# A change to a kernel

A Trainium2 kernel in raw Bass. Each change is traced through the code before it is run; then its result is given, and at the end why.

## The inputs

From the reference program:

~~~python
kernel_name = 'mk_sandwich_d1_jaxref_r8_e04fa8'
_drawn_inputs = setup_inputs
def setup_inputs(seed: int=0):
    np.random.seed(seed)
    _w = jnp.asarray
    def _L0_attn_setup():
        import jax, jax.numpy as jnp
        import numpy as np
        DIM = 256
        HIDDEN = 256
        HEADS = 4
        HD = HIDDEN // HEADS
        EPS = 1e-06
        BATCH = 4
        SEQ = 256
        key = jax.random.key(seed)
        k0, k1, k2, k3 = jax.random.split(key, 4)
        s = 0.02
        x = jax.random.normal(k0, (BATCH, SEQ, DIM), dtype=jnp.float32)
        W_in = jax.random.normal(k1, (HIDDEN, DIM), dtype=jnp.float32) * s
        W_gate = jax.random.normal(k2, (4 * HIDDEN, HIDDEN), dtype=jnp.float32) * s
        b_gate = jnp.zeros((4 * HIDDEN,), dtype=jnp.float32)
        rms_w = jnp.ones((HD,), dtype=jnp.float32)
        W_out = jax.random.normal(k3, (DIM, HIDDEN), dtype=jnp.float32) * s
        return {'x': x, 'W_in': W_in, 'W_gate': W_gate, 'b_gate': b_gate, 'rms_w': rms_w, 'W_out': W_out}
    _L0_attn_in = _L0_attn_setup()
    def _L0_ffn_setup():
        import jax, jax.numpy as jnp
        import numpy as np
        ALPHA = 1.702
        LIMIT = 7.0
        TOP_K = 4
        B, S, H = (1, 128, 256)
        E, D = (16, 256)
        key = jax.random.key(seed)
        ks = jax.random.split(key, 7)
        s = 0.02
        return {'hidden_states': jax.random.normal(ks[0], (B, S, H), dtype=jnp.float32), 'router_weight': jax.random.normal(ks[1], (E, H), dtype=jnp.float32) * s, 'router_bias': jax.random.normal(ks[2], (E,), dtype=jnp.float32) * s, 'gate_up_proj': jax.random.normal(ks[3], (E, H, 2 * D), dtype=jnp.float32) * s, 'gate_up_proj_bias': jax.random.normal(ks[4], (E, 2 * D), dtype=jnp.float32) * s, 'down_proj': jax.random.normal(ks[5], (E, D, H), dtype=jnp.float32) * s, 'down_proj_bias': jax.random.normal(ks[6], (E, H), dtype=jnp.float32) * s}
    _L0_ffn_in = _L0_ffn_setup()
    _d = {'L0_attn_x': _L0_attn_in['x'], 'L0_attn_W_in': _L0_attn_in['W_in'], 'L0_attn_W_gate': _L0_attn_in['W_gate'], 'L0_attn_b_gate': _L0_attn_in['b_gate'], 'L0_attn_rms_w': _L0_attn_in['rms_w'], 'L0_attn_W_out': _L0_attn_in['W_out'], 'L0_ffn_router_weight': _L0_ffn_in['router_weight'], 'L0_ffn_router_bias': _L0_ffn_in['router_bias'], 'L0_ffn_gate_up_proj': _L0_ffn_in['gate_up_proj'], 'L0_ffn_gate_up_proj_bias': _L0_ffn_in['gate_up_proj_bias'], 'L0_ffn_down_proj': _L0_ffn_in['down_proj'], 'L0_ffn_down_proj_bias': _L0_ffn_in['down_proj_bias']}
    _x0 = _d['L0_attn_x']
    _d['L0_attn_x'] = jax.random.normal(jax.random.fold_in(jax.random.key(seed), 1), (16, 256, 256), dtype=_x0.dtype)
    del _x0
    return _d
def setup_inputs(seed=0):
    import zlib
    import numpy as np
    out = dict(_drawn_inputs(seed))
    spreads = {'L0_attn_b_gate': (0.0, 0.1), 'L0_attn_rms_w': (1.0, 0.2)}
    factors = {}
    for name, (base, spread) in spreads.items():
        noise = np.random.default_rng([zlib.crc32(name.encode()), seed]).standard_normal(out[name].shape)
        drawn = base * np.exp(spread * noise) if base else spread * noise
        out[name] = jnp.asarray(drawn.astype(out[name].dtype))
    for name, factor in factors.items():
        out[name] = (out[name] * factor).astype(out[name].dtype)
    return out
~~~

## The kernel

This version passes the check below. Parts that the changes do not touch are left out, as marked.

~~~python
import concourse.bass as bass
from concourse import mybir
from contextlib import ExitStack
import math
import numpy as np
P = 128
BATCH, SEQ, DIM = 16, 256, 256
TOKENS = BATCH * SEQ
HEADS, HD = 4, 64
PAIRS = 2
KT = DIM // P
BLK = 512
BT = BLK // P
NBLK = TOKENS // BLK
NTILE = TOKENS // P
GATES = 4 * DIM
CHUNKS = GATES // P
E, TOPK, FF = 16, 4, 256
ROW = DIM + 2 * E
REGION = TOKENS + P
PAD0 = E * REGION
ZROWS = TOKENS * TOPK
TILES = (ZROWS + E * (P - 1)) // P
UN = 8
YU = 12
ARENA = 15136
MU = 16
NB = 3
NX = 3
A_LAG, D_LAG = 3, 4
HELD = 12
EARLY = 64
AHEAD = 8
PADS_AT = 38
EARLY_AT = 4
COUNT_AT = 21
HEAD = 18
SOLO = 12
LATE = TILES - EARLY
SPARE = TILES - ZROWS // P
LIMIT, ALPHA = 7.0, 1.702
GLU_TOP = LIMIT * (1.0 + math.tanh(LIMIT * ALPHA / 2))
EXP_LOW = 40
LN_EPS, RMS_EPS = 1e-5, 1e-6
MAGIC = float(0x5F1FFFF9)
ROOT_A, ROOT_B = 0.375 * 0.703952253, 0.375 * 0.703952253 * 2.38924456
SUMS = 2
BATCHES = ((0, 1, 2, 3), (4, 5, 6), (7,))
PAIRED = 4
PART = 1024
PARTS_GU, PARTS_DN = E * KT * 2 * FF // PART, E * KT * DIM // PART
PARTS = PARTS_GU + PARTS_DN
GU0 = PARTS_DN + 1
SLOTS = PARTS + 2
XRING = 5
CONV_DN = ((1, 6), (1, 7), (2, 2), (2, 4), (2, 6), (3, 2), (3, 4), (3, 6))
CONV_GU = ((4, 2), (4, 4), (4, 6), (5, 2), (5, 4), (5, 6), (6, 2), (6, 4), (6, 6), (7, 2), (7, 4), (7, 6),
           (8, 0), (8, 1), (8, 2), (8, 3))
SQUARE_AT = (((0, 6), (0, 7), (0, 7), (1, 0), (1, 1), (1, 2), (1, 3), (1, 3)) + ((1, 4),) * 3
             + ((1, 5),) * 2 + ((1, 7), (2, 0)) + ((2, 4),) * 3 + ((2, 5),) * 2 + ((3, 0),) + ((3, 4),) * 3)
X_BITS, A_BITS = 11, 9
C_IDENT, C_HALF, C_IOTA, C_BASE, C_DEST, C_SEL = 0, 128, 130, 146, 162, 178
C_PAD = C_SEL + 8 * P
C_SPARE = C_PAD + 2 * E
C_LEN = C_SPARE + 2 * SPARE
DUMP0 = TOKENS
B_TRI, B_ONE = 0, 128
B_LEN = 256
def constants():
    c = np.zeros((P, C_LEN), np.float32)
    p = np.arange(P)
    c[:, C_IDENT:C_IDENT + P] = np.eye(P)
    c[:, C_HALF:C_HALF + 2] = (p[:, None] // HD) == np.arange(2)
    c[:, C_IOTA:C_IOTA + E] = np.arange(E)
    c[:, C_BASE:C_BASE + E] = np.arange(E) * REGION
    c[:, C_DEST:C_DEST + BT] = P * np.arange(BT) + p[:, None]
    for j in range(BT):
        for q in range(PAIRS):
            for half in range(2):
                lo = C_SEL + (j * PAIRS + q) * P + half * HD
                c[j * HEADS + 2 * q + half, lo:lo + HD] = 1.0
    c.view(np.int32)[:, C_PAD:C_SPARE:2] = DUMP0 + P * np.arange(E) + p[:, None]
    c.view(np.int32)[:, C_SPARE:C_LEN:2] = DUMP0 + P * (E + np.arange(SPARE)) + p[:, None]
    b = np.zeros((P, B_LEN), np.float32)
    b[:, B_TRI:B_TRI + P] = p[:, None] < p
    b[:, B_ONE:B_ONE + P] = 1.0
    return c, b
class Link:
    def __init__(self, eng, sem):
        self.eng, self.sem, self.n = eng, sem, 0
    def __call__(self, ins, apart=False):
        ins.then_inc(self.sem, 1)
        self.n += 1
        self.eng.wait_ge(self.sem, self.n)
        if apart:
            self.eng.nop(nofuse=True)
    def send(self, ins):
        ins.then_inc(self.sem, 1)
        self.n += 1
        return self.n
    def wait(self, count):
        self.eng.wait_ge(self.sem, count)
def build(nc, x, w_in, w_gate, b_gate, rms_w, w_out, w_router, b_router, w_gu, b_gu, w_dn, b_dn,
          cst, cstb, out):
    f32, bf16, f16 = mybir.dt.float32, mybir.dt.bfloat16, mybir.dt.float16
    i32, u32 = mybir.dt.int32, mybir.dt.uint32
    ALU = mybir.AluOpType
    ACT = mybir.ActivationFunctionType
    AX = mybir.AxisListType.X
    ds = bass.ds
    ctx = ExitStack()
    with ctx:
        def sb(name, shape, dt=f32):
            return ctx.enter_context(nc.sbuf_tensor(name, shape, dt))
        def sem(name):
            return ctx.enter_context(nc.semaphore(name))
        routed = nc.dram_tensor("routed", [PAD0 + SPARE * P, ROW], f32, kind="Internal").ap()
        neg_mem = nc.dram_tensor("neg_mem", [E, 2 * FF], f32, kind="Internal").ap()
        bias_mem = nc.dram_tensor("bias_mem", [E, 2 * FF], f32, kind="Internal").ap()
        routed16 = routed.bitcast(f16)
        pairs = routed.rearrange("r (c two) -> (r c) two", two=2)
        sums = [nc.dram_tensor(f"sums{a}", [TOKENS + (E + SPARE) * P, DIM], f32, kind="Internal").ap() for a in range(SUMS)]
        X = sb("X", [P, XRING * BT, DIM])
        W = sb("W", [P, SLOTS * PART])
        K = sb("K", [P, C_LEN])
        KB = sb("KB", [P, B_LEN], bf16)
        Wd = sb("Wd", [P, NTILE, E])
        x2_own = sb("x2_own", [P, PART])
        Bdn = sb("Bdn", [E, DIM])
        tab_row = [sb(f"tab_row{h}", [1, n], i32) for h, n in enumerate((EARLY, LATE))]
        tab_e = [sb(f"tab_e{h}", [1, n], i32) for h, n in enumerate((EARLY, LATE))]
        tab_m = [sb(f"tab_m{h}", [1, n], i32) for h, n in enumerate((EARLY, LATE))]
        tab_pad = sb("tab_pad", [1, E], i32)
        small = sb("small", [P, 1024])
        zero = sb("zero", [P, DIM])
        arena = sb("arena", [P, ARENA])
        PS = ctx.enter_context(nc.psum_tensor("PS", [P, 8, 512], f32))
        W16 = W[:, :].bitcast(f16)
        KBf = W[:, 0:B_LEN]
        last_rows = w_gu[P - 1:P, :].rearrange("o (e k x) -> o e k x", e=E, k=KT)[:, :, KT - 1, :]
        ident = K[:, C_IDENT:C_IDENT + P]
        triB, oneB = KB[:, B_TRI:B_TRI + P], KB[:, B_ONE:B_ONE + P]
        at = [0]
        def cut(n, parts=P):
            lo = at[0]
            at[0] += n
            assert at[0] <= ARENA
            return arena[0:parts, lo:lo + n]
        WcT = cut(KT * GATES).rearrange("p (k g) -> p k g", k=KT)
        xn = cut(BT * DIM).rearrange("p (j d) -> p j d", j=BT)
        xT = cut(KT * BLK).rearrange("p (k t) -> p k t", k=KT)
        g_i, g_c, g_f = [cut(PART).rearrange("p (k t) -> p k t", k=PAIRS) for _ in range(3)]
        cell = cut(PART).rearrange("p (k t) -> p k t", k=PAIRS)
        stage = at[0]
        g_o = [cut(PART).rearrange("p (k t) -> p k t", k=PAIRS) for _ in range(2)]
        csq = cut(PART).rearrange("p (k t) -> p k t", k=PAIRS)
        cn = hT = csq
        yn_flat = cut(PART)
        yn = yn_flat.rearrange("p (j d) -> p j d", j=BT)
        x2T = yn_flat.rearrange("p (k t) -> p k t", k=KT)
        WoT = cut(PAIRS * DIM).rearrange("p (k g) -> p k g", k=PAIRS)
        WrT = cut(KT * E).rearrange("p (k g) -> p k g", k=KT)
        rows_flat = [cut(BT * ROW) for _ in range(2)]
        rows = [r.rearrange("p (j d) -> p j d", j=BT) for r in rows_flat]
        rows16 = [r.bitcast(f16) for r in rows]
        WgT = arena[:, stage:stage + KT * GATES].rearrange("p (k g) -> p k g", k=KT)
        WiT = arena[:, stage + KT * GATES:stage + KT * GATES + KT * DIM].rearrange("p (k g) -> p k g", k=KT)
        brow, nrow = [r[0:E, 0:2 * FF] for r in rows_flat]
        x2 = x2_own[:, :].rearrange("p (j d) -> p j d", j=BT)
        junk = W16[:, GU0 * 2 * PART:GU0 * 2 * PART + PART].bitcast(bf16)
# ... lines 171 to 187 left out
        def tiny(n, dt=f32, parts=P):
            lo = sat[0]
            sat[0] += n
            assert sat[0] <= 1024
            v = small[0:parts, lo:lo + n]
            return v if dt == f32 else v.bitcast(dt)
        bG = tiny(CHUNKS)
        rmsw = tiny(1)
        r_sub = tiny(E)
# ... lines 197 to 232 left out
        before = sb("before", [P, E], bf16)
# ... lines 234 to 248 left out
        gate_mm, gate_act, f_ready = sem("gate_mm"), sem("gate_act"), sem("f_ready")
# ... lines 250 to 261 left out
        cnt_mm, cols_ready = sem("cnt_mm"), sem("cols_ready")
# ... lines 263 to 280 left out
        def steps(step):
            for s in range(NBLK + 1):
                step(s)
        def block_x(b):
            return X[:, BT * (b % XRING):BT * (b % XRING + 1), :]
        def order(n):
            return PARTS_GU + n if n < PARTS_DN else n - PARTS_DN
        def place(c):
            return c - PARTS_GU if c >= PARTS_GU else GU0 + c
        def held(table, top, eng, first, n):
            _, values = nc.values_load_multi_w_load_instructions(
                table[0:1, ds(first, n)], engines=[eng], min_val=0, max_val=top,
                skip_runtime_bounds_check_because="the table holds counts, capped at the last spare tile")
            return values
        def part(j):
            return (0, j, EARLY - j) if j < EARLY else (1, j - EARLY, TILES - j)
        def acc_bank(j):
            return j % 3 if j < HEAD else j % 2 if j < EARLY else (j - EARLY + 2) % 3
        def x2T_bank(t, k):
            return k if t < NBLK - 1 else 5 + 2 * k
        def act_bank(t):
            return 4 if t < SOLO else 4 + t % 2
        def y_bank(t):
            return 6 if t < SOLO else 6 + t % 2
        def tiles(step, eng=None, name=None):
            known = []
            for j in range(TILES + D_LAG):
                if name and j + 2 >= len(known) and len(known) < TILES:
                    h, at, left = part(len(known))
                    if at == 0:
# ... lines 311 to 316 left out
        def source(c):
            return W[:, (place(c) + 1) * PART:(place(c) + 2) * PART]
        def halves(c):
            both = W16[:, place(c) * 2 * PART:(place(c) + 1) * 2 * PART].rearrange(
                "p (e h x) -> p h e x", e=2 if c >= PARTS_GU else 1, h=2)
            return both[:, 0, :, :], both[:, 1, :, :]
        def on(s0, lag):
            return 0 <= s0 - lag < NBLK
        @block.sync
        def _(sp):
            sp.sem_inc(squared, 1)
            sp.sem_inc(y2_ready, 2)
            def load_x(b):
                sp.dma_start(block_x(b), x_v[:, BT * b:BT * (b + 1), :]).then_inc(blk_in[b], 16)
# ... lines 331 to 357 left out
            def store_x1(t):
                sp.wait_ge(r3_ready, t + 1)
                sp.dma_start(out_v[:, BT * t:BT * (t + 1), :], block_x(t)).then_inc(x1_sent, 16)
            def ring_x(b):
                store_x1(b - XRING)
                sp.wait_ge(x1_sent, 16 * (b - XRING + 1))
                sp.wait_ge(x2_ready, b - XRING + 1)
                load_x(b)
# ... lines 366 to 383 left out
            def pad(e):
                if e == 0:
                    sp.wait_ge(tab_ready, 2)
                first = held(tab_pad, E * REGION - P, mybir.EngineType.SP, e, 1)
                sp.dma_start(routed[ds(first[0], P), :], K[:, C_PAD - DIM:C_SPARE]).then_inc(pad_sent, 16)
            sp.wait_ge(gate_mm, NBLK * CHUNKS)
            rows_at, pairs_at = [], []
            for j in range(TILES):
# ... lines 392 to 421 left out
            sp.wait_ge(out_sent, 16 * (NBLK - 1))
            sp.wait_ge(last_sent, 32)
        @block.tensor
        def _(pe):
            mm = nc.tensor.matmul
            pe.wait_ge(s_gate, 16 * 2)
            for n in range(2):
                for m in range(KT):
                    for k in range(KT):
                        last = mm(PS[:, 2 * n + m, :], WiT[:, k, m * P:(m + 1) * P],
                                  WgT[:, k, n * 512:(n + 1) * 512], start=(k == 0), stop=(k == KT - 1))
                    last.then_inc(wc_mm, 1)
            def keep_busy(count, bank):
                for _ in range(count):
                    mm(PS[:, bank, 0:B_LEN], triB, KB[:, :], start=True, stop=True)
            def transposes_x(t):
                pe.wait_ge(xn_ready, t + 1)
                for k in range(KT):
                    for j in range(BT):
                        last = nc.tensor.transpose(PS[:, k, j * P:(j + 1) * P], xn[:, j, k * P:(k + 1) * P], ident)
                    last.then_inc(xT_mm, 1)
            def gates(t, c):
                if t or c >= 2:
                    pe.wait_ge(gate_act, 8 * t + (c - 1))
                for k in range(KT):
                    if c == 0:
                        pe.wait_ge(xT_ready, 2 * t + (k + 1))
                    last = mm(PS[:, 2 + c % 2, :], WcT[:, k, c * P:(c + 1) * P], xT[:, k, :],
                              start=(k == 0), stop=(k == KT - 1))
                last.then_inc(gate_mm, 1)
            def mean_square(t):
                if t < 1:
                    keep_busy(8, 6)
                pe.wait_ge(csq_ready, t + 1)
                for j in range(BT):
                    for q in range(PAIRS):
                        last = mm(PS[:, 6, HEADS * j + 2 * q:HEADS * j + 2 * q + 2], csq[:, q, j * P:(j + 1) * P],
                                  K[:, C_HALF:C_HALF + 2], start=True, stop=True)
                last.then_inc(ms_mm, 1)
            def rms_transpose(t):
                pe.wait_ge(rms_ready, t + 1)
                nc.tensor.transpose(PS[0:BT * HEADS, 6, P:2 * P], rs[:, BT:BT + BT * HEADS], ident).then_inc(rT_mm, 1)
            def rms_spread(t):
                if t:
                    pe.wait_ge(yn_ready, t)
                if t < 1:
                    keep_busy(6, 4)
                pe.wait_ge(rT_ready, t + 1)
                for q in range(PAIRS):
                    for j in range(BT):
                        lo = C_SEL + (j * PAIRS + q) * P
                        last = mm(PS[:, 4 + q, j * P:(j + 1) * P], K[0:BT * HEADS, lo:lo + P], rT,
                                  start=True, stop=True)
                last.then_inc(rb_mm, 1)
            def out_product(t):
                pe.wait_ge(h_ready, t + 1)
                for j in range(BT):
                    for q in range(PAIRS):
                        last = mm(PS[:, 4 + j // 2, (j % 2) * DIM:(j % 2 + 1) * DIM], hT[:, q, j * P:(j + 1) * P],
                                  WoT[:, q, :], start=(q == 0), stop=(q == PAIRS - 1))
                last.then_inc(y_mm, 1)
            def transposes_x2(t):
                pe.wait_ge(x2_ready, t + 1)
                for k in range(KT):
                    if t == NBLK - 1 and k:
                        pe.wait_ge(slot_ready, t)
                    for j in range(BT):
                        last = nc.tensor.transpose(PS[:, x2T_bank(t, k), j * P:(j + 1) * P], x2[:, j, k * P:(k + 1) * P], ident)
                    last.then_inc(x2T_mm, 1)
            def logits(t):
                if t:
                    pe.wait_ge(slot_ready, t)
                if t == 0:
                    pe.wait_ge(wr_ready, 2)
                    pe.wait_ge(scale_ready, 1)
                pe.wait_ge(x2T_ready, 2 * t + 2)
                for j in range(BT):
                    for k in range(KT):
                        last = mm(logit[:, j, :], x2T[:, k, j * P:(j + 1) * P], WrT[:, k, :],
                                  start=(k == 0), stop=(k == KT - 1))
                last.then_inc(log_mm, 1)
            def ranks(t):
                pe.wait_ge(chosen_ready, t + 1)
                pe.wait_ge(before_ready, t + 1)
                R = PS[:, 7, 256:256 + BT * E].rearrange("p (j e) -> p j e", e=E)
                if t == EARLY_AT:
                    mm(PS[:, 7, 448:448 + E], oneB, before[:, :], start=True, stop=False)
                    mm(PS[:, 7, 448:448 + E], oneB, chosen[:, 0, :], start=False, stop=False)
                    for j in range(1, BT):
                        mm(PS[:, 7, 448:448 + E], oneB, chosen[:, j, :], start=False, stop=(j == BT - 1))
                mm(R, triB, chosen[:, :, :], start=True, stop=False)
                mm(R, oneB, before[:, :].unsqueeze(1).to_broadcast([P, BT, E]), start=False, stop=False)
                for j in range(BT - 1):
                    last = mm(R[:, j + 1:BT, :], oneB,
                              chosen[:, j:j + 1, :].to_broadcast([P, BT - 1 - j, E]),
                              start=False, stop=(j == BT - 2))
                last.then_inc(rank_mm, 1)
            def peaks(n):
                pe.wait_ge(peak_ready, n + 1)
                nc.tensor.transpose(PS[:, 7, 320:320 + P], spread, ident).then_inc(peak_mm, 1)
            def table_rows(h):
                pe.wait_ge(cols_ready, h + 1)
                n = LATE if h else EARLY
                for i in range(2):
                    last = mm(PS[0:1, 2, P + i * P:P + i * P + n], cols[:, i:i + 1], K[:, C_IDENT:C_IDENT + n],
                              start=True, stop=True)
                last.then_inc(tab_mm, 1)
            def step(s):
                new, mid, old = on(s, 0), on(s, 1), on(s, 2)
                for c in range(CHUNKS):
                    if (s, c) == (NBLK, 2):
                        table_rows(0)
                    if c == CHUNKS - 1 and on(s, -1):
                        transposes_x(s + 1)
                    if s == 1 and new and c == 0:
                        keep_busy(6, 6)
                    if new:
                        gates(s, c)
                    if c == 1 and mid:
                        mean_square(s - 1)
                    if (s, c) in ((1, 4), (4, 0)):
                        peaks(s // 4)
                    if c == 3 and mid:
                        rms_transpose(s - 1)
                    if c == 3 and mid:
                        rms_spread(s - 1)
                    if c == 3 and old:
                        transposes_x2(s - 2)
                    if s < NBLK:
                        if c == 4 and old:
                            logits(s - 2)
                        if c == 4 and mid:
                            out_product(s - 1)
                        if c == 6 and old:
                            ranks(s - 2)
                if s == NBLK:
                    logits(NBLK - 2)
                    out_product(NBLK - 1)
            pe.wait_ge(s_const, 32)
            pe.wait_ge(s_w, 16 * 8)
            pe.wait_ge(wc_copy, 2)
            transposes_x(0)
            pe.wait_ge(kb_ready, 1)
            pe.wait_ge(wc_copy, 4)
            steps(step)
            pe.wait_ge(low_done, PARTS)
            def row_transposes(j):
                pe.wait_ge(x_in[j % UN], 16 * (j // UN + 1))
                if j >= 1:
                    pe.wait_ge(xq_ready, j)
                for k in range(2 * KT):
                    last = nc.tensor.transpose(xT16[:, k * P:(k + 1) * P], xrow[j % UN][:, k * P:(k + 1) * P], ident16[:, :])
                last.then_inc(x_mm, 1)
            def gate_up(j, e):
                acc = PS[:, acc_bank(j), :]
                pe.wait_ge(xq_ready, j + 1)
                if HEAD + 2 <= j < EARLY:
                    pe.wait_ge(act_ready, j - 1)
                w = W16[:, ds(e * (2 * PART) + GU0 * 2 * PART, 2 * PART)]
                for k in range(KT):
                    hi, lo = [w[:, h * PART + k * 2 * FF:h * PART + (k + 1) * 2 * FF] for h in range(2)]
                    mm(acc, xq[j % NX][:, k, :], hi, start=(k == 0), stop=False)
                    mm(acc, xq[j % NX][:, k, :], lo, start=False, stop=False)
                    last = mm(acc, xq[j % NX][:, KT + k, :], hi, start=False, stop=(k == KT - 1))
                last.then_inc(gu_mm, 1)
            def act_transposes(j):
                pe.wait_ge(act_ready, j + 1)
                if j == 0:
                    pe.wait_ge(yn_ready, NBLK)
                elif j <= SOLO:
                    pe.wait_ge(al_ready, j)
                elif j == SOLO + 1:
                    pe.wait_ge(x2T_ready, KT * NBLK)
                for k in range(KT):
                    last = nc.tensor.transpose(PS[:, act_bank(j), k * P:(k + 1) * P],
                                               act_[j % NB][:, k * P:(k + 1) * P], ident)
                last.then_inc(aT_mm, 1)
            def down(j, e):
                pe.wait_ge(y2_ready, j + (2 if j <= SOLO else 1))
                if j == SOLO + 1:
                    pe.wait_ge(slot_ready, NBLK)
                pe.wait_ge(ah_ready, j + 1)
                pe.wait_ge(al_ready, j + 1)
                acc = PS[:, y_bank(j), 0:DIM]
                w = W16[:, ds(e * PART, PART)]
                for k in range(KT):
                    hi, lo = [w[:, h * PART // 2 + k * DIM:h * PART // 2 + (k + 1) * DIM] for h in range(2)]
                    mm(acc, ah[j % 2][:, k, :], hi, start=(k == 0), stop=False)
                    mm(acc, ah[j % 2][:, k, :], lo, start=False, stop=False)
                    last = mm(acc, al[j % 2][:, k, :], hi, start=False, stop=(k == KT - 1))
                last.then_inc(y2_mm, 1)
            def tile_step(j, new, old):
                if j + 1 < TILES:
                    row_transposes(j + 1)
                if 0 <= j - A_LAG < TILES:
                    act_transposes(j - A_LAG)
                if j >= D_LAG:
                    down(j - D_LAG, old)
                if j < TILES:
                    gate_up(j, new)
                if j == 0:
                    ranks(NBLK - 2)
                if j == 4:
                    transposes_x2(NBLK - 1)
                if j == 6:
                    logits(NBLK - 1)
                if j == 9:
                    ranks(NBLK - 1)
                if j == COUNT_AT:
                    pe.wait_ge(before_ready, NBLK + 1)
                    mm(PS[:, 2, 0:E], oneB, before[:, :], start=True, stop=True).then_inc(cnt_mm, 1)
                if j == COUNT_AT + 3:
                    table_rows(1)
            pe.wait_ge(ident16_ready, 1)
            pe.wait_ge(gate_act, CHUNKS * NBLK)
            row_transposes(0)
            tiles(tile_step, pe, mybir.EngineType.PE)
            def transpose_weights(g):
                if g >= 2:
                    pe.wait_ge(sT_ready, g - 1)
                for u in range(BT):
                    last = nc.tensor.transpose(PS[0:E, 6 + g % 2, u * P:(u + 1) * P], Wd[:, BT * g + u, :], ident)
                last.then_inc(sT_mm, 1)
            def biases(g):
                pe.wait_ge(sT_ready, g + 1)
                if g >= 3:
                    pe.wait_ge(t_ready, g - 2)
                for u in range(BT):
                    last = mm(PS[:, 2 * (g % 3) + u // 2, (u % 2) * DIM:(u % 2 + 1) * DIM],
                              sT[g][:, u * P:(u + 1) * P], Bdn[:, :], start=True, stop=True)
                last.then_inc(bias_mm, 1)
            pe.wait_ge(y2_ready, TILES + 2)
            pe.wait_ge(s_bdn, 16)
            transpose_weights(0)
            transpose_weights(1)
            for g in range(NBLK):
                biases(g)
                if g + 2 < NBLK:
                    transpose_weights(g + 2)
        @block.scalar
        def _(act):
            def copy(o, i, **kw):
                return nc.scalar.activation(o, i, ACT.Copy, **kw)
            def evac_wc(n, m):
                act.wait_ge(wc_mm, 2 * n + m + 1)
                copy(WcT[:, m, n * 512:(n + 1) * 512], PS[:, 2 * n + m, :]).then_inc(wc_copy, 1)
            def evac_x(t):
                for k in range(KT):
                    act.wait_ge(xT_mm, 2 * t + (k + 1))
                    copy(xT[:, k, :], PS[:, k, :]).then_inc(xT_ready, 1)
            def gate_chunk(t, c):
                kind, q = c // 2, c % 2
                if c == 0 and t >= 1:
                    act.wait_ge(u_ready, t)
                if c == 2 and t >= 1:
                    act.wait_ge(cell_ready, t)
                if c == 6 and t >= 2:
                    act.wait_ge(h_ready, t - 1)
                act.wait_ge(gate_mm, 8 * t + (c + 1))
                nc.scalar.activation((g_c, g_i, g_f, g_o[t % 2])[kind][:, q, :], PS[:, 2 + c % 2, :],
                                     ACT.Exp if kind == 1 else ACT.Tanh, bias=bG[:, c:c + 1],
                                     scale=1.0 if kind < 2 else 0.5).then_inc(gate_act, 1)
                if c == 5:
                    act.wait_ge(gate_act, 8 * t + 6)
                    copy(g_f, g_f, bias=0.5, scale=0.5).then_inc(f_ready, 1)
            def norm_x(t):
                for j in range(BT):
                    n = slice(BT * t + j, BT * t + j + 1)
                    last = nc.scalar.activation(xn[:, j, :], block_x(t)[:, j, :], ACT.Identity,
                                                bias=mr1[:, n], scale=r1[:, n])
                last.then_inc(xn_ready, 1)
            def norm_x1(t):
                act.wait_ge(r3_ready, t + 1)
                if t:
                    act.wait_ge(lo_ready, t)
                for j in range(BT):
                    last = nc.scalar.activation(x2[:, j, 0:DIM - 1], block_x(t)[:, j, 0:DIM - 1],
                                                ACT.Identity, bias=mr3[:, j:j + 1], scale=rs[:, j:j + 1])
                last.then_inc(x2_ready, 1)
            def row_high(t):
                if t < 2:
                    act.wait_ge((bias_out, nrow_out)[t], 16)
                act.wait_ge(x2_ready, t + 1)
                if t >= 2:
                    for lane in range(2):
                        act.wait_ge(rows_sent[lane], 16 * (BT * TOPK // 2) * (t - 1))
                copy(rows16[t % 2][:, :, 0:DIM], x2, scale=float(2 ** X_BITS)).then_inc(hi_ready, 1)
            def square(t):
                act.wait_ge(cell_ready, t + 1)
                if t:
                    act.wait_ge(y_mm, t)
                nc.scalar.activation(csq, cell, ACT.Square).then_inc(csq_ready, 1)
            def rms_row(t):
                act.wait_ge(rT_mm, t + 1)
                copy(rT, PS[0:BT * HEADS, 6, P:2 * P]).then_inc(rT_ready, 1)
            def tanh_c(t):
                act.wait_ge(cn_ready, t + 1)
                nc.scalar.activation(cn, cn, ACT.Tanh, scale=rmsw).then_inc(tanh_ready, 1)
            def norm_y(t):
                act.wait_ge(r2_ready, t + 1)
                if t:
                    act.wait_ge(log_mm, t)
                for j in range(BT):
                    last = nc.scalar.activation(yn[:, j, :], PS[:, 4 + j // 2, (j % 2) * DIM:(j % 2 + 1) * DIM],
                                                ACT.Identity, bias=mr2[:, j:j + 1], scale=r2[:, j:j + 1])
                last.then_inc(yn_ready, 1)
            def evac_x2(t):
                for k in range(KT):
                    act.wait_ge(x2T_mm, 2 * t + (k + 1))
                    copy(x2T[:, k, :], PS[:, x2T_bank(t, k), :]).then_inc(x2T_ready, 1)
            def weights_exp(t):
                act.wait_ge(wdiff, t + 1)
                nc.scalar.activation(wexp, wexp, ACT.Exp).then_inc(wexp_ready, 1)
            def squares(n):
                c = order(n)
                if c == PARTS_GU:
                    act.wait_ge(s_down, 16 * PARTS_DN // 2)
                if c < PARTS_GU and c % 2 == 0:
                    act.wait_ge(s_moe[c // 2], 16)
                act.wait_ge(squared, n + 1)
                nc.scalar.activation(junk, source(c), ACT.Square, accum_out=ssq[:, c:c + 1]).then_inc(squared, 1)
            def high(n):
                c = order(n)
                if n == 0:
                    act.wait_ge(scale_ready, 1)
                if n == PARTS_DN:
                    act.wait_ge(scale_ready, 2)
                    act.wait_ge(bias_in, 16)
                if n:
                    act.wait_ge(low_done, n)
                hi, lo = halves(c)
                nc.scalar.activation(hi, source(c).rearrange("p (e x) -> p e x", e=2 if c >= PARTS_GU else 1), ACT.Copy,
                                     scale=w_scale[c >= PARTS_GU]).then_inc(high_done, 1)
            def weight_work(s, c):
                for n, at in enumerate(SQUARE_AT):
                    if at == (s, c):
                        squares(n)
                for n, at in enumerate(CONV_DN + CONV_GU):
                    if at == (s, c):
                        high(n)
            def step(s):
                new, mid, old = on(s, 0), on(s, 1), on(s, 2)
                for c in range(CHUNKS):
                    if c == 4 and old:
                        evac_x2(s - 2)
                    if c == 4 and mid:
                        tanh_c(s - 1)
                    if c == 0 and mid:
                        square(s - 1)
                    if c == CHUNKS - 1 and on(s, -1):
                        act.wait_ge(gate_mm, 8 * s + 8)
                        evac_x(s + 1)
                    if new:
                        gate_chunk(s, c)
                    if c == CHUNKS - 1 and mid:
                        norm_y(s - 1)
                    if c == CHUNKS - 1 and old:
                        row_high(s - 2)
                    if c == 1 and on(s, -1):
                        act.wait_ge(r1_ready, (1, 2, 3, 3, 3, 4, 5, 6)[s + 1])
                        norm_x(s + 1)
                    if c == 3 and mid:
                        rms_row(s - 1)
                    if c == 3 and old:
                        norm_x1(s - 2)
                    if c == 5 and old:
                        weights_exp(s - 2)
                    weight_work(s, c)
            def next_to_last():
                s = NBLK
                square(s - 1)
                weight_work(s, 0)
                rms_row(s - 1)
                norm_x1(s - 2)
                weight_work(s, 1)
                tanh_c(s - 1)
                evac_x2(s - 2)
                weight_work(s, 2)
                row_high(s - 2)
                weight_work(s, 3)
            evac_wc(0, 0)
            act.wait_ge(r1_ready, 1)
            norm_x(0)
            evac_wc(0, 1)
            evac_wc(1, 0)
            evac_wc(1, 1)
            evac_x(0)
            act.wait_ge(half_b, 1)
            for s in range(NBLK):
                step(s)
            next_to_last()
            def evac_row(j):
                act.wait_ge(x_mm, j + 1)
                if j >= NX:
                    act.wait_ge(gu_mm, j + 1 - NX)
                copy(xq[j % NX].rearrange("p k t -> p (k t)"), xT16).then_inc(xq_ready, 1)
            def tile_step(j):
                if j + 1 < TILES:
                    evac_row(j + 1)
                if 0 <= j - A_LAG < TILES:
                    t = j - A_LAG
                    act.wait_ge(aT_mm, t + 1)
                    copy(ah[t % 2], PS[:, act_bank(t), 0:FF].rearrange("p (k t) -> p k t", k=KT),
                         scale=act_scale).then_inc(ah_ready, 1)
                if j >= D_LAG:
                    t = j - D_LAG
                    u = t % YU
                    act.wait_ge(meta_in[t % MU], 16 * (t // MU + 1))
                    if t >= YU:
                        act.wait_ge(y_sent[u], 16 * (t // YU))
                    act.wait_ge(y2_mm, t + 1)
                    copy(yb[u], PS[:, y_bank(t), 0:DIM], scale=wgt[t % MU]).then_inc(y2_ready, 1)
                if j < TILES:
                    act.wait_ge(gu_mm, j + 1)
                    nc.scalar.activation(sg[j % NB], PS[:, acc_bank(j), 0:FF], ACT.Tanh, scale=tanh_scale).then_inc(sg_ready, 1)
                if j == 0:
                    norm_y(NBLK - 1)
                if j == 3:
                    norm_x1(NBLK - 1)
                if j == 5:
                    evac_x2(NBLK - 1)
                if j == 7:
                    row_high(NBLK - 1)
                if j == 8:
                    weights_exp(NBLK - 1)
            evac_row(0)
            weights_exp(NBLK - 2)
            tiles(tile_step)
            def evac_weights(g):
                act.wait_ge(sT_mm, g + 1)
                copy(sT[g], PS[0:E, 6 + g % 2, :]).then_inc(sT_ready, 1)
            def batch_of(g):
                b = [g in groups for groups in BATCHES].index(True)
                return b, BT * (g - BATCHES[b][0])
            def shift_last(g):
                b, m = batch_of(g)
                act.wait_ge(rz_ready, b + 1)
                for u in range(BT):
                    nc.scalar.activation(block_x(g)[:, u, :], block_x(g)[:, u, :], ACT.Identity,
                                         bias=mr4[b % 2][:, m + u:m + u + 1]).then_inc(shift_ready, 1)
            def norm_z(g):
                b, m = batch_of(g)
                act.wait_ge(rz_ready, b + 1)
                n = b % 2
                for u in range(BT):
                    last = nc.scalar.activation(z[g][:, u, :], z[g][:, u, :], ACT.Identity,
                                                bias=mr4[n][:, m + u:m + u + 1], scale=r4[n][:, m + u:m + u + 1])
                last.then_inc(yz_ready, 1)
            for g in range(4):
                evac_weights(g)
            for g in range(NBLK - 1):
                if g + 4 < NBLK:
                    evac_weights(g + 4)
                norm_z(g)
            shift_last(NBLK - 1)
        @block.gpsimd
        def _(pool):
            def wait(s, n):
                pool.wait_ge(s, n)
                if not isinstance(n, int):
                    pool.nop(nofuse=True)
# ... lines 883 to 904 left out
            def late_row(n):
                t, jk = divmod(BT * TOPK * (NBLK - 2) + AHEAD + n, BT * TOPK)
                if jk == 0:
                    pool.wait_ge(slot_ready, t + 1)
                    pool.wait_ge(lo_ready, t + 1)
                idx = slot[t % 2][:, jk:jk + 1].bitcast(u32)
                pool.indirect_dma_start(routed, bass.IndirectOffsetOnAxis(ap=idx, axis=0),
                                        rows[t % 2][:, jk // TOPK, :], None).then_inc(rows_sent[jk % 2], 16)
            for j in range(TILES):
# ... lines 914 to 920 left out
                pool.indirect_dma_start(sums[j % SUMS], bass.IndirectOffsetOnAxis(ap=dst[j % MU], axis=0),
                                        yb[u], None, compute_op=ALU.add).then_inc(y_sent[u], 16)
                if j % 2 and j // 2 < 2 * BT * TOPK - AHEAD:
                    late_row(j // 2)
            def both(g):
                pool.wait_ge(blk_in[g], 32)
                pool.wait_ge(z2_in[g], 16)
                nc.gpsimd.tensor_tensor(z2[g].rearrange("p u d -> p (u d)"), z[g].rearrange("p u d -> p (u d)"),
                                        z2[g].rearrange("p u d -> p (u d)"), ALU.add).then_inc(both_ready, 1)
# ... lines 930 to 936 left out
        def _(dve):
            v = nc.vector
            L = Link(dve, v_link)
            def newton(w, o, last=None):
                a, b, y, s = na[:, 0:w], nb_[:, 0:w], ny[:, 0:w], nv[:, 0:w]
                L(v.tensor_scalar(y.bitcast(i32), s.bitcast(i32), -0.5, MAGIC, ALU.mult, ALU.add))
                L(v.tensor_tensor(a, y, y, ALU.mult))
                L(v.scalar_tensor_tensor(b, a, -ROOT_A, s, ALU.mult, ALU.mult))
                L(v.scalar_tensor_tensor(y, b, ROOT_B, y, ALU.add, ALU.mult))
                L(v.tensor_tensor(a, y, y, ALU.mult))
                L(v.scalar_tensor_tensor(b, a, 64.0 / 9, s, ALU.mult, ALU.mult))
                L(v.scalar_tensor_tensor(a, b, -10.0 / 3, b, ALU.add, ALU.mult))
                (last or L)(v.scalar_tensor_tensor(o, a, 5.0, y, ALU.add, ALU.mult))
# ... lines 950 to 952 left out
            def stats_x(b):
                for j in range(BT):
                    last = v.bn_stats(st2[:, j, :], block_x(b)[:, j, :])
                L(last, True)
                for j in range(BT):
                    last = v.bn_aggr(mv1[:, BT * b + j, :], st2[:, j, :])
                L(last)
            def norms_x(lo, hi):
                L(v.tensor_scalar(nv[:, 0:hi - lo], mv1[:, lo:hi, 1], LN_EPS, None, ALU.add))
                newton(hi - lo, r1[:, lo:hi])
                v.scalar_tensor_tensor(mr1[:, lo:hi], mv1[:, lo:hi, 0], -1.0, r1[:, lo:hi], ALU.mult,
                                       ALU.mult).then_inc(r1_ready, 1)
# ... lines 965 to 984 left out
            def scan(t):
                dve.wait_ge(gate_act, 8 * t + 4)
                L(v.tensor_tensor(g_i, g_i, g_c, ALU.mult))
                dve.sem_inc(u_ready, 1)
                dve.wait_ge(f_ready, t + 1)
                for q in range(PAIRS):
                    for b in range(BLK // SEQ):
                        w = slice(b * SEQ, (b + 1) * SEQ)
                        last = v.tensor_tensor_scan(cell[:, q, w], g_f[:, q, w], g_i[:, q, w], 0.0,
                                                    ALU.mult, ALU.add)
                last.then_inc(cell_ready, 1)
            def stats(src, mv, eps):
                dve.nop(nofuse=True)
                for j in range(BT):
                    last = v.bn_stats(st2[:, j, :], src(j))
                L(last, True)
                for j in range(BT):
                    last = v.bn_aggr(mv[:, j, :], st2[:, j, :])
                L(last)
                L(v.tensor_scalar(nv[:, 0:BT], mv[:, :, 1], eps, None, ALU.add))
            def residual(t):
                dve.wait_ge(yn_ready, t + 1)
                L(v.tensor_tensor(block_x(t), block_x(t), yn, ALU.add))
                stats(lambda j: block_x(t)[:, j, :], mv3, LN_EPS)
            def block_norms(t, mid, old, ahead):
                if not old:
                    L(v.memset(nv[:, 0:BT], 1.0))
                if ahead:
                    L(v.tensor_scalar(nv[:, BT + BT * HEADS:2 * BT + BT * HEADS], mv1[:, BT * ahead:BT * (ahead + 1), 1],
                                      LN_EPS, None, ALU.add))
                if mid:
                    dve.wait_ge(ms_mm, t + 1)
                    L(v.tensor_scalar(nv[:, BT:BT + BT * HEADS], PS[:, 6, 0:BT * HEADS], 1.0 / HD, RMS_EPS,
                                      ALU.mult, ALU.add))
                    def done(ins):
                        ins.then_inc(rms_ready, 1)
                        dve.wait_ge(rms_ready, t + 1)
                    w = BT + BT * HEADS + (BT if ahead else 0)
                    newton(w, rs[:, 0:w], done)
                else:
                    newton(BT, rs[:, 0:BT])
                if old:
                    v.scalar_tensor_tensor(mr3, mv3[:, :, 0], -1.0, rs[:, 0:BT], ALU.mult, ALU.mult).then_inc(r3_ready, 1)
                if ahead:
# ... lines 1029 to 1031 left out
            def y_stats(t):
                dve.wait_ge(y_mm, t + 1)
                stats(lambda j: PS[:, 4 + j // 2, (j % 2) * DIM:(j % 2 + 1) * DIM], mv2, 4 * LN_EPS)
            def y_norm(done=r2_ready):
                a, b, y, x = na[:, 0:BT], nb_[:, 0:BT], ny[:, 0:BT], nv[:, 0:BT]
                L(v.tensor_scalar(y.bitcast(i32), x.bitcast(i32), -0.5, MAGIC, ALU.mult, ALU.add))
                L(v.tensor_tensor(a, y, y, ALU.mult))
                L(v.scalar_tensor_tensor(b, a, -ROOT_A, x, ALU.mult, ALU.mult))
                L(v.scalar_tensor_tensor(y, b, ROOT_B, y, ALU.add, ALU.mult))
                L(v.tensor_tensor(a, y, y, ALU.mult))
                L(v.scalar_tensor_tensor(b, a, 64.0 / 9, x, ALU.mult, ALU.mult))
                L(v.scalar_tensor_tensor(a, b, -10.0 / 3, b, ALU.add, ALU.mult))
                L(v.scalar_tensor_tensor(r2, a, 5.0, y, ALU.add, ALU.mult))
                v.scalar_tensor_tensor(mr2, mv2[:, :, 0], -1.0, r2, ALU.mult, ALU.mult).then_inc(done, 1)
            def scale_cell(t):
                dve.wait_ge(rb_mm, t + 1)
                v.tensor_tensor(cn, cell, PS[:, 4:6, :], ALU.mult).then_inc(cn_ready, 1)
            def hidden(t):
                dve.wait_ge(tanh_ready, t + 1)
                v.scalar_tensor_tensor(hT, g_o[t % 2], 1.0, cn, ALU.add, ALU.mult).then_inc(h_ready, 1)
            JK = [P, BT, TOPK, E]
# ... lines 1053 to 1066 left out
            def row_low(t):
                dve.wait_ge(hi_ready, t + 1)
                v.scalar_tensor_tensor(rows16[t % 2][:, :, DIM:2 * DIM], x2, float(2 ** X_BITS),
                                       rows16[t % 2][:, :, 0:DIM], ALU.mult, ALU.subtract).then_inc(lo_ready, 1)
# ... lines 1071 to 1082 left out
            def slots(t):
# ... lines 1084 to 1088 left out
                L(v.tensor_tensor(prod[:, :, :, :], oh[:, :, :, :],
                                  slot_e[:, :, :].unsqueeze(2).to_broadcast(JK), ALU.mult))
                with nc.allow_low_precision("one term of a sum is not zero, and it is an integer"):
                    v.tensor_reduce(slot[t % 2].rearrange("p (j k) -> p j k", k=TOPK), prod[:, :, :, :], AX,
                                    ALU.add).then_inc(slot_ready, 1)
                L(v.tensor_reduce(mstep[:, :], chosen[:, :, :].rearrange("p j e -> p e j"), AX, ALU.add))
                v.tensor_tensor(before[:, :], before[:, :], mstep[:, :], ALU.add).then_inc(before_ready, 1)
            def peak_row(which):
                lo, hi = ((0, PARTS_GU), (PARTS_GU, PARTS))[which]
                dve.wait_ge(squared, 1 + (PARTS_DN if which else PARTS))
                L(v.tensor_reduce(peak, ssq[:, lo:hi], AX, ALU.max))
                v.tensor_copy(spread, peak.to_broadcast([P, P])).then_inc(peak_ready, 1)
# ... lines 1101 to 1108 left out
                def power(o, sign, exponent):
                    return v.tensor_scalar(o.bitcast(i32), expo, sign * 2.0 ** 23, exponent * 2.0 ** 23, ALU.mult, ALU.add)
# ... lines 1111 to 1125 left out
            def low():
                n = lows[0]
                lows[0] += 1
                dve.wait_ge(high_done, n + 1)
                hi, lo = halves(order(n))
                e = 2 if order(n) >= PARTS_GU else 1
                v.scalar_tensor_tensor(lo, source(order(n)).rearrange("p (e x) -> p e x", e=e), w_scale[e - 1],
                                       hi, ALU.mult, ALU.subtract).then_inc(low_done, 1)
# ... lines 1134 to 1154 left out
            def left_over():
                L(v.memset(taken, 0.0))
                L(v.tensor_scalar(ends, ends, float(EARLY), None, ALU.min))
                L(v.tensor_copy(taken[:, 0:1], ends[:, 0:1]))
                L(v.tensor_tensor(taken[:, 1:E], ends[:, 1:E], ends[:, 0:E - 1], ALU.subtract))
                L(v.tensor_tensor(rise, taken[:, 1:E + 1], taken[:, 0:E], ALU.subtract))
                L(v.tensor_scalar(rise, rise, float(P), float(REGION), ALU.mult, ALU.add))
                L(v.tensor_tensor(from_row, taken[:, 0:1], nth, ALU.add))
                L(v.tensor_scalar(from_row, from_row, float(P), None, ALU.mult))
            def table_ints(h):
                n = LATE if h else EARLY
                row_at, e_at = [PS[0:1, 2, P + i * P:P + i * P + n] for i in range(2)]
                dve.wait_ge(tab_mm, h + 1)
                v.tensor_copy(tab_e[h][:, :], e_at)
                L(v.tensor_scalar(e_base[:, 0:n], e_at, float(DIM // 2), None, ALU.add))
                v.tensor_copy(tab_row[h][:, :], row_at)
                v.scalar_tensor_tensor(tab_m[h][:, :], row_at, float(ROW // 2), e_base[:, 0:n], ALU.mult,
                                       ALU.add).then_inc(tab_ready, 1)
            def step(s):
                mid, old = on(s, 1), on(s, 2)
                if mid:
                    scan(s - 1)
                if s == 4:
                    scales(0)
                if old:
                    residual(s - 2)
                if 2 <= s < NBLK:
                    low()
                ahead = s + 2 if XRING <= s + 2 < NBLK else 0
                if ahead:
                    dve.wait_ge(blk_in[ahead], 16)
                    stats_x(ahead)
                if mid or old:
                    block_norms(s - 1, mid, old, ahead)
                if on(s, 3):
                    row_low(s - 3)
                    row_tails(s - 3)
                    slots(s - 3)
                if mid:
                    scale_cell(s - 1)
                if s == 1:
                    peak_row(1)
                if 2 <= s < NBLK:
                    low()
                if mid:
                    hidden(s - 1)
                if s == 1:
                    scales(1)
                if old:
                    choose(s - 2)
                if s >= 2:
                    low()
                if mid:
                    y_stats(s - 1)
                    y_norm()
                if s == 1:
                    low()
                if s == 3:
                    peak_row(0)
                if s == EARLY_AT + 3:
                    table_cols(0)
                    left_over()
# ... lines 1217 to 1239 left out
            def a_low(j):
                dve.wait_ge(ah_ready, j + 1)
                v.scalar_tensor_tensor(al[j % 2], PS[:, act_bank(j), 0:FF].rearrange("p (k t) -> p k t", k=KT),
                                       act_scale, ah[j % 2], ALU.mult, ALU.subtract).then_inc(al_ready, 1)
# ... lines 1244 to 1307 left out
            def add_last(g):
                b = len(BATCHES) - 1
                m = BT * (g - BATCHES[b][0])
                for u in range(BT):
                    dve.wait_ge(shift_ready, u + 1)
                    last = v.scalar_tensor_tensor(z[g][:, u, :], z[g][:, u, :], r4[b % 2][:, m + u:m + u + 1],
                                                  block_x(g)[:, u, :], ALU.mult, ALU.add)
                    if u % 2:
                        last.then_inc(last_ready, 1)
# ... lines 1317 to 1319 left out
def kernel(**inputs):
# ... lines 1321 to 1323 left out
    def tiles_of(w):
        return np.ascontiguousarray(w.reshape(-1, P, w.shape[-1]).transpose(1, 0, 2))
    order = (3, 0, 1, 2)
    wg = a["L0_attn_W_gate"].reshape(PAIRS, 2, 4, HD, DIM)[:, :, order].transpose(2, 0, 1, 3, 4).reshape(GATES, DIM)
    bg = a["L0_attn_b_gate"].reshape(PAIRS, 2, 4, HD)[:, :, order].transpose(2, 0, 1, 3).reshape(CHUNKS, P)
    gu = a["L0_ffn_gate_up_proj"].reshape(E, KT, P, FF, 2).transpose(2, 0, 1, 4, 3)
    dn = a["L0_ffn_down_proj"].reshape(E, KT, P, DIM).transpose(2, 0, 1, 3)
    cst, cstb = constants()
    arrays = {
# ... lines 1333 to 1336 left out
        "rms_w": np.ascontiguousarray(np.tile(a["L0_attn_rms_w"], 2).reshape(P, 1)),
# ... lines 1338 to 1349 left out
    args = [nc.dram_tensor(n, v.shape, f32, kind="ExternalInput").ap() for n, v in arrays.items()]
    out = nc.dram_tensor("out", [TOKENS, DIM], f32, kind="ExternalOutput").ap()
# ... lines 1352 to 1355 left out
~~~

## The check

Each version is built for the chip and then run in the instruction-level simulator with its race detector on. The run must end, and the outputs must be finite and agree with the reference within bounds. A version can fail by a data race, a semaphore race, a deadlock, NaN or inf, wrong values, a read of memory that it has not written, or a refusal by the build. The simulator fills memory that was never written with NaN and refuses most reads of bytes that still belong to an earlier tile. The race detector takes semaphore waits and drains, with what follows from them, as order. Queue order serves between TensorE's matmuls and transposes, except in the row-tile case below; on another engine it does not order a compute instruction's write after an earlier compute instruction's read, whatever the distance. It also counts as data races, when nothing orders them, two engines on one PSUM bank and 32-partition quadrant, reads included; two matmuls from different row tiles of one tiling mode into one bank and quadrant; and two Pool instructions in which different Q7 cores both read or both write the same 16 partitions, the cores being counted from each operand's start partition. A wait on an engine's compute instruction covers its earlier compute instructions. Most reads of SBUF or PSUM bytes last written under another tensor's name are refused, padding included.

## Change 1, to the kernel above

~~~diff
--- before.py
+++ after.py
@@ -53,11 +53,11 @@
 GU0 = PARTS_DN + 1
 SLOTS = PARTS + 2
 XRING = 5
-CONV_DN = ((1, 6), (1, 7), (2, 2), (2, 4), (2, 6), (3, 2), (3, 4), (3, 6))
-CONV_GU = ((4, 2), (4, 4), (4, 6), (5, 2), (5, 4), (5, 6), (6, 2), (6, 4), (6, 6), (7, 2), (7, 4), (7, 6),
+CONV_DN = ((1, 6), (1, 7), (2, 2), (2, 5), (2, 6), (3, 2), (3, 5), (3, 6))
+CONV_GU = ((4, 2), (4, 5), (4, 6), (5, 2), (5, 5), (5, 6), (6, 2), (6, 5), (6, 6), (7, 2), (7, 5), (7, 6),
            (8, 0), (8, 1), (8, 2), (8, 3))
-SQUARE_AT = (((0, 6), (0, 7), (0, 7), (1, 0), (1, 1), (1, 2), (1, 3), (1, 3)) + ((1, 4),) * 3
-             + ((1, 5),) * 2 + ((1, 7), (2, 0)) + ((2, 4),) * 3 + ((2, 5),) * 2 + ((3, 0),) + ((3, 4),) * 3)
+SQUARE_AT = ((0, 6), (0, 7), (0, 7), (1, 0), (1, 1), (1, 2), (1, 3), (1, 3), (1, 5), (1, 5), (1, 5), (1, 6), (1, 7), (1, 7),
+             (2, 0), (2, 2), (2, 5), (2, 5), (2, 6), (2, 7), (3, 0), (3, 5), (3, 5), (3, 6))
 X_BITS, A_BITS = 11, 9
 C_IDENT, C_HALF, C_IOTA, C_BASE, C_DEST, C_SEL = 0, 128, 130, 146, 162, 178
 C_PAD = C_SEL + 8 * P
@@ -529,7 +529,7 @@
             def step(s):
                 new, mid, old = on(s, 0), on(s, 1), on(s, 2)
                 for c in range(CHUNKS):
-                    if (s, c) == (NBLK, 2):
+                    if (s, c) == (NBLK, 3):
                         table_rows(0)
                     if c == CHUNKS - 1 and on(s, -1):
                         transposes_x(s + 1)
@@ -537,23 +537,24 @@
                         keep_busy(6, 6)
                     if new:
                         gates(s, c)
-                    if c == 1 and mid:
+                    if c == 2 and mid:
                         mean_square(s - 1)
-                    if (s, c) in ((1, 4), (4, 0)):
+                    if (s, c) in ((1, 6), (4, 0)):
                         peaks(s // 4)
                     if c == 3 and mid:
                         rms_transpose(s - 1)
-                    if c == 3 and mid:
+                    if c == 4 and mid:
                         rms_spread(s - 1)
-                    if c == 3 and old:
+                    if c == 4 and old:
                         transposes_x2(s - 2)
                     if s < NBLK:
-                        if c == 4 and old:
+                        if c == 5 and old:
                             logits(s - 2)
-                        if c == 4 and mid:
+                        if c == 5 and mid:
                             out_product(s - 1)
-                        if c == 6 and old:
+                        if c == CHUNKS - 1 and old:
                             ranks(s - 2)
+                            keep_busy(4, 6)
                 if s == NBLK:
                     logits(NBLK - 2)
                     out_product(NBLK - 1)
@@ -762,9 +763,9 @@
             def step(s):
                 new, mid, old = on(s, 0), on(s, 1), on(s, 2)
                 for c in range(CHUNKS):
-                    if c == 4 and old:
+                    if c == 5 and old:
                         evac_x2(s - 2)
-                    if c == 4 and mid:
+                    if c == 5 and mid:
                         tanh_c(s - 1)
                     if c == 0 and mid:
                         square(s - 1)
~~~

### Trace

1. The diff, hunk by hunk.
 - CONV_DN/CONV_GU: highs at (s,4) move to (s,5). These are ACT slots for `high`, touching W, `high_done` and `low_done`.
 - SQUARE_AT: redistributed. Touches `squared`, `ssq` and `junk`.
 - `table_rows(0)`: (8,2) to (8,3), bank 2.
 - PE `mean_square`: c=1 to 2, bank 6. `peaks(0)`: (1,4) to (1,6), bank 7.
 - `rms_spread` (banks 4, 5) and `transposes_x2` (banks 0, 1): c=3 to 4.
 - `logits` (reading x2T) and `out_product` (banks 4, 5): c=4 to 5. `ranks` (bank 7): c=6 to 7.
 - New `keep_busy(4, 6)` after `ranks`: bank 6, columns 0:256.
 - ACT `evac_x2` and `tanh_c`: c=4 to 5.

2. Do the lists keep their counts? PARTS_DN = 16·2·256/1024 = 8, PARTS_GU = 16, PARTS = 24. CONV_DN has 8 entries and CONV_GU 12+4 = 16. SQUARE_AT has 8 through (1,3), 11 after three (1,5), 12 at (1,6), 14 after two (1,7), then (2,0) 15, (2,2) 16, two (2,5) 18, (2,6) 19, (2,7) 20, (3,0) 21, two (3,5) 23, (3,6) 24. The order is monotonic, so each `act.wait_ge(squared, n + 1)` is met by the previous square.

3. Can `high` and `low` now block each other? DVE runs low 0 at the end of step 1, then three per step: after `residual`, before `hidden`, after `choose`. Step 2 takes lows 1, 2, 3 from highs at (1,7), (2,2), (2,5). Low 2 precedes `hidden(1)`, and its high at (2,2) precedes `tanh_c` at (2,5). High 3 at (2,5) waits `low_done` 3, meaning low 2, which is ahead of `hidden`. In that ACT slot `weights_exp` needs `wdiff` from `choose`, ahead of low 3 on DVE. No cycle.
 Middle trip, step 4: low 7 uses (3,6), low 8 uses (4,2), low 9 uses (4,5). High 8 needs `scale_ready` 2 from `scales(0)`, early in DVE step 4 and fed by the unmoved `peaks(1)` at (4,0). Last full trip, step 7: lows 16, 17, 18 use (6,6), (7,2), (7,5). The late CONV_GU entries at s=8 are unchanged.

4. Does moving `peaks(0)` to (1,6) deadlock with `high(0)` at (1,6)? `peak_row(1)` waits `squared` 9: the initial 1 plus squares 0 to 7, all placed by (1,3). It runs before `hidden(0)`, and DVE then meets `scales(1)`. PE reaches (1,6) after `out_product(0)`, which needs `hidden(0)`. `gates(1,6)` needs `gate_act` 8+5 = 13, chunk 4, already done. `peaks` follows with only `peak_ready`. ACT waits at `high(0)` for `scale_ready`, needing nothing after it on ACT. `y_stats(0)` comes after `scales(1)` and before low 0; ACT `norm_y(0)` at c=7 follows. The chain moves. The body of `scales` is partly left out; the next bank 7 write, `logits(0)`, waits `scale_ready` 1.

5. Does the last square at (3,6) starve `peak_row(0)`? It waits `squared` 25, at the end of DVE step 3 after `y_norm`. In ACT's (3,6) the square comes ahead of high 7, which waits `low_done` 7, low 6 after `choose(1)`, which precedes `peak_row(0)`. ACT gets through; the count becomes 25. High 8 overwrites the `junk` slot only after `scale_ready` 2, so after all squares. Loads on SP are partly left out; square 15 moves earlier, but has c=7, covered by the `s_moe[3]` wait of square 14.

6. Is PE against ACT and DVE in one step still free of cycles? Take s=4.
 - ACT c=0 does `square(3)`; PE c=2 waits `csq_ready` 4. DVE `block_norms` sets `rms_ready`, awaited by PE at c=3 after `gates(4,3)`.
 - ACT c=3 does chunk 3, `rms_row`, `norm_x1(2)`. PE c=4 issues `gates(4,4)`, needing `gate_act` 35, then `rms_spread` waits `rT_ready` 4 and `transposes_x2(2)` waits `x2_ready` 3. Both come from ACT c=3.
 - ACT chunk 4 needs `gates(4,4)`, issued earlier. At c=5 `evac_x2` and `tanh_c` need `x2T_mm` and, through `scale_cell`, `rb_mm`, both from PE c=4.
 - PE `gates(4,5)` needs chunk 3. `logits(2)` needs `x2T_ready` 6 and `out_product(3)` needs `h_ready` 4, both reachable from ACT c=5 before chunk 5. `weights_exp` follows.
 - PE c=7 issues `transposes_x(5)` and `gates(4,7)` before `ranks(2)`, so ACT's `evac_x` does not depend on `ranks`.
 Moving both sides of the c=4 to 5 group together leaves no cycle.

7. Does `keep_busy(4, 6)` hit a bank 6 reader? It runs for s = 2 to 7. Readers are DVE `block_norms`, `PS[:, 6, 0:BT * HEADS]`, and ACT `rms_row`, `PS[0:BT * HEADS, 6, P:2 * P]`. The first is covered by `rms_transpose`'s wait on `rms_ready`, the second by `rms_spread`'s wait on `rT_ready`, both earlier in the PE queue that step. The next `mean_square` writes afresh with start=True on the same queue. No accumulation is open in bank 6; the Trainium skill, on PSUM, confines a start's clearing to the written bank and quadrants. Operands triB and KB are bf16 with a 256-column output, legal.

8. Does `table_rows(0)` race with the last chunk reads in bank 2? At s=8 there are no gates. The order is `mean_square(7)` at c=2, then `table_rows(0)` at the top of c=3. `csq_ready` 8 comes from ACT's `square(7)` after chunk (7,6) was read, so that read is finished. The order of this last step equals the old one.

9. Remaining reuse. `transposes_x2` into banks 0 and 1 follows gates that waited for `xT_ready`. `transposes_x(s+1)` follows `logits`, which waited for `x2T_ready`. `rms_spread` waits `yn_ready`, covering `norm_y`'s and, through `r2_ready`, `y_stats`'s reads of banks 4 and 5. `out_product` waits `h_ready`, after `scale_cell`'s read. `ranks` keeps its `chosen_ready` and `before_ready` waits, and the next `logits` waits `slot_ready`. `peaks(1)` waits `peak_ready`, and DVE's `slots(1)` comes after `scales(0)`. `table_cols` and `slots` are partly left out; PE instructions newly ahead of `ranks` touch banks 0, 1, 2 and 3 only.

10. Weighing. No fault was met: values are unchanged and every moved wait has an earlier producer. The riskiest new access is the bank 6 write of `keep_busy(4, 6)`, closed by `pe.wait_ge(rT_ready, t + 1)` together with the `rms_ready` wait. The forecast is a pass, with residual doubt in the omitted bodies.

Verdict before the run: it passes the check (chance of passing: 92 in 100).

### Result

The version passed the check. It also gave the right result on a Trainium2 chip.

## Why change 1 passed

A near version failed with a data race:

~~~text
PsumBankConflict: PSUM bank conflict (core 0): PE WRITE(PS) and the earlier Activation READ(PS) both use PSUM bank 2, partitions 0-31, and nothing orders them: the earlier instruction is Activation instruction #258 and engine PE is only synchronized with Activation instructions through #257.
Prior Instruction I-15077 : ACT Activation wait:S[gate_mm]>=63 out=[dt.float32@arena_set+9216:[[15136, 128], [1, 512]]] in=[dt.float32@PS_set+1024:[[4096, 128], [1, 512]], dt.float32@small_set+6:[[1024, 128], [1, 1]], 0.5, 0] func=ActivationFunctionType.Tanh  update:S[gate_act]++1
[cut]
~~~

From that version to this one:

~~~diff
--- before.py
+++ after.py
@@ -530,5 +530,5 @@
                 new, mid, old = on(s, 0), on(s, 1), on(s, 2)
                 for c in range(CHUNKS):
-                    if (s, c) == (NBLK, 2):
+                    if (s, c) == (NBLK, 3):
                         table_rows(0)
                     if c == CHUNKS - 1 and on(s, -1):
~~~

The weak point is PSUM bank 2 at s = 8. `gates(7, 6)` writes bank 2 + 6 % 2 = 2, and ACT reads it after `gate_mm` reaches 8·7 + 7 = 63, the wait in the message. Then `table_rows(0)` writes bank 2. Its own `pe.wait_ge(cols_ready, h + 1)` did not bring that read into PE's order, as the near run shows. The last gate product, `gates(7, 7)`, waits only for `gate_act` 62, which covers chunk (7, 5).

The order comes from `pe.wait_ge(csq_ready, t + 1)` in `mean_square(7)`. `square(7)` follows chunk (7, 6) on ACT, so `csq_ready` 8 covers that read. The original had `mean_square(7)` at c = 1 and `table_rows(0)` at c = 2. Change 1 moves the first to c = 2 and, with `if (s, c) == (NBLK, 3):`, the second to c = 3.

The near version kept `(NBLK, 2)`. There `table_rows(0)` stands at the top of the c = 2 pass, ahead of `mean_square(7)`, and the message reports a PE write to bank 2, partitions 0-31, which fits it (the PE instruction itself is cut from the print), against the Activation read of chunk (7, 6).

The deciding rule, in the check and in the message, is that two engines on one bank and quadrant need an order. The Trainium skill's PSUM page makes such an overlap a hardware error.

The trace in hindsight. The forecast was right. Step 8 decided it: `csq_ready` 8 comes from `square(7)`, after chunk (7, 6) was read, and `mean_square(7)` precedes `table_rows(0)`. The near run confirms that this order is needed.

Step 9 is false in "touch banks 0, 1, 2 and 3 only": what newly precedes `ranks` is `transposes_x` (banks 0 and 1) and `gates(s, 7)` (bank 3), so banks 0, 1 and 3.

Step 4 calls `logits(0)` a bank 7 write, though the definition of `logit` is left out. Steps 4, 5 and 9 also rested on left-out parts of `scales`, the loads, `slots` and `table_cols`; the pass shows no fault there in the simulator.

To carry over. When a PE instruction that carries a wait is moved later, check each later PSUM write on that queue that had relied on the wait and has none of its own covering the earlier reader; here `table_rows(0)` had to stay behind `mean_square(7)`.
